# Graph convolution, linear attention and routed experts over 1250 nodes

A Trainium2 kernel in raw Bass, and a series of changes to it. Each change is traced through the code, then its result is given.

The kernel runs a graph layer over 1250 nodes of width 512: edge aggregation, linear attention, layer normalization and routing to eight experts. Each engine has its own program, ordered against the others by named semaphores; `psum_plan` gives nearly every PSUM use a bank, a fill count and the readers that must finish before the bank is refilled. Most large products use a high and a low `F32R` tile per operand, where ACT writes the high part and the vector engine or Pool subtracts to get the low part. Adjacency counts are built in 13 blocks of 98 nodes by matmuls of one-hot tiles `HOT_S` and `HOT_D`, with trip counts read from `tab`, and `BEHIND` places attention work behind the blocks. SBUF tensors sit at fixed offsets and many share bytes, so a semaphore must order the last reader of one before the first writer of the next.

## The inputs

The reference program's inputs, by name, type and shape:

~~~text
x: float32 [1250, 512]
src: int32 [20000]
dst: int32 [20000]
L0_gnn_W1: float32 [512, 512]
L0_gnn_b1: float32 [512]
L0_gnn_W2: float32 [512, 512]
L0_gnn_b2: float32 [512]
L0_mix_Wq: float32 [512, 512]
L0_mix_Wk: float32 [512, 512]
L0_mix_Wv: float32 [512, 512]
L0_mix_W1: float32 [512, 512]
L0_mix_W2: float32 [512, 512]
L0_ffn_gate_weight: float32 [1, 512, 8]
L0_ffn_experts: float32 [8, 512, 512]
~~~

## The kernel

This version passes the check below. Parts that the changes do not touch are left out, as marked.

~~~python
from contextlib import ExitStack
import numpy as np
import concourse.bass as bass
from concourse import mybir
ALU = mybir.AluOpType
ACT = mybir.ActivationFunctionType
F32 = mybir.dt.float32
F32R = mybir.dt.float32r
BF16 = mybir.dt.bfloat16
F16 = mybir.dt.float16
I32 = mybir.dt.int32
U32 = mybir.dt.uint32
I8 = mybir.dt.int8
AX = mybir.AxisListType.X
N, D, E = 1250, 512, 20000
NE, TOPK = 8, 1250 // 8
TT = 125
NT = N // TT
C = D // 128
ET = 125
NE_T = E // ET
UN = 3
DB = 98
NB = -(-N // DB)
NPAD = NB * DB
SPANS = [(0, 4), (4, 8), (8, NB)]
EXACT = 4096.0
LN_EPS, CLIP_EPS, SINKHORN = 1e-5, 1e-6, 8
SLOT = TOPK // 2
NS = NE * 2
SHIFTS = [27, 23, 19, 15, 11, 7, 3, 0]
KB = 1024
BEHIND = ([[("context", 2 * b), ("context", 2 * b + 1)] for b in range(5)]
          + [[], [("values", 0)]]
          + [[("attend", i) for i in part] for part in ((0, 1), (2, 3), (4, 5), (6, 7), (8,), (9,))])
def psum_plan():
    uses, filled, readers, turn = {}, [0] * 8, [[] for _ in range(8)], {}
    def use(name, banks, *read_by):
        k = turn.get(banks, 0)
        turn[banks] = k + 1
        b = banks[k % len(banks)]
        uses[name] = (b, filled[b] + 1, readers[b])
        filled[b] += 1
        readers[b] = list(read_by)
    low, high, every = (0, 1, 2, 3), (4, 5, 6, 7), tuple(range(8))
    use("bounds", (0,), ("blen_ready", 1))
    for i in range(NT):
        use(f"xt{i}", high, ("xth_ready", i + 1), ("xtl_ready", i + 1))
    use("bases", (1,), ("tab_ready", 1))
    for i in range(NT):
        use(f"k{i}", low, ("k_stored", i + 1), ("kmax_step", i + 1))
    for i in range(NT):
        if i == 4:
            use("kmt", (4,), ("diag_ready", 1))
        if i == 7:
            use("kmb", (4,), ("k_shift", NT))
        use(f"q{i}", (5, 6, 7), ("rmax_ready", i + 1), ("q_exp", i + 1))
# ... lines 58 to 103 left out
def gps_block(nc, x_in, src_t, dst_t, dst_in, gW1T, gb1, gW2T, gb2, WqT, WkT, Wv, mW1, mW2T,
              gate_w, experts, out):
    plan = psum_plan()
    scratch = nc.dram_tensor("scratch", [N, 2 * D], F32).ap()
    with ExitStack() as ctx:
        base = nc.sbuf_base + (-nc.sbuf_base) % 32
        def at(name, shape, dt, off):
            return nc.alloc_sbuf_tensor_at(name, shape, dt, offset=base + int(off))
        areas = {"a": [int(162.5 * KB), 168 * KB], "b": [204 * KB, int(207.8 * KB)],
                 "c": [148 * KB, 160 * KB]}
        def small(name, shape, dt, area):
            size = int(np.prod(shape[1:])) * mybir.dt.size(dt)
            off = areas[area][0]
            areas[area][0] += size + (-size) % 32
            assert areas[area][0] <= areas[area][1], (name, areas[area])
            return at(name, shape, dt, off)
        def sem(name):
            return ctx.enter_context(nc.semaphore(name))
        X = at("X", [128, NT, D], F32, 0)
        XNH = at("XNH", [128, NT, D], F32R, 20 * KB)
        XNL = at("XNL", [128, NT, D], F32R, 40 * KB)
        H1H = at("H1H", [128, NT, D], F32R, 20 * KB)
        H1L = at("H1L", [128, NT, D], F32R, 40 * KB)
        XTH = at("XTH", [128, C, N], F32R, 60 * KB)
        XTL = at("XTL", [128, C, N], F32R, 80 * KB)
        EH = at("EH", [128, 4, D], F32R, 60 * KB)
        EL = at("EL", [128, 4, D], F32R, 68 * KB)
        TH = at("TH", [128, C, D], F32R, 60 * KB)
        TL = at("TL", [128, C, D], F32R, 68 * KB)
        QTH = at("QTH", [128, 2, C, TT + 3], F32R, 60 * KB)
        QTL = at("QTL", [128, 2, C, TT + 3], F32R, 64 * KB)
        VPH = at("VPH", [128, C, D], F32R, 76 * KB)
        VPL = at("VPL", [128, C, D], F32R, 84 * KB)
        HOT_S = at("HOT_S", [128, UN, N], BF16, 92 * KB)
        HOT_D = at("HOT_D", [128, UN, DB], BF16, 99.375 * KB)
        ZH = at("ZH", [128, C, N], F32R, 60 * KB)
        ZL = at("ZL", [128, C, N], F32R, 80 * KB)
        WKH = at("WKH", [128, C, D], F32R, 100 * KB)
        WKL = at("WKL", [128, C, D], F32R, 108 * KB)
        W1H = at("W1H", [128, C, D], F32R, 100 * KB)
        W1L = at("W1L", [128, C, D], F32R, 108 * KB)
        WVH = at("WVH", [128, C, D], F32R, 100 * KB)
        WVL = at("WVL", [128, C, D], F32R, 108 * KB)
        WQH = at("WQH", [128, C, D], F32R, 116 * KB)
        WQL = at("WQL", [128, C, D], F32R, 124 * KB)
        MPH = at("MPH", [128, C, D], F32R, 116 * KB)
        MPL = at("MPL", [128, C, D], F32R, 124 * KB)
        XF = at("XF", [128, NT, D], F32, 132 * KB)
        K = at("K", [128, NT, D], F32, 132 * KB)
        RAW_C = at("RAW_C", [128, C, D], F32, 152 * KB)
        AT = at("AT", [128, NB, NT, DB], F32R, 100 * KB)
        AL = at("AL", [128, NB, NT, DB], I8, 150 * KB)
        RAW_A = at("RAW_A", [128, C, D], F32, 168 * KB)
        RAW_B = at("RAW_B", [128, C, D], F32, 176 * KB)
        KMAX = at("KMAX", [128, D], F32, 186 * KB)
        Q = at("Q", [128, NT, D], F32, 168 * KB)
        W2H = at("W2H", [128, C, D], F32R, 188 * KB)
        W2L = at("W2L", [128, C, D], F32R, 196 * KB)
        CPH = at("CPH", [128, C, D], F32R, 188 * KB)
        CPL = at("CPL", [128, C, D], F32R, 196 * KB)
        DROW = at("DROW", [128, 2, ET], I32, 40 * KB)
        EDGE = at("EDGE", [128, 2, NE_T], I32, 41 * KB)
        grp = at("grp", [128, 2, 2], F32, 43 * KB)
        blk = at("blk", [128, 2], F32, 43 * KB + 32)
        blh = at("blh", [128, 7], F32, 43 * KB + 64)
        dg2 = at("dg2", [128, 2, NE_T], F32, 44 * KB)
        gio = at("gio", [128, 3, NE_T], F32, 46 * KB)
        bw = at("bw", [128, 4, NE_T], F32, 48 * KB)
        G1H = at("G1H", [128, C, D], F32R, 168 * KB)
        G1L = at("G1L", [128, C, D], F32R, 176 * KB)
        AC = at("AC", [128, 2, 5, DB], F32R, 184 * KB)
        G2H = at("G2H", [128, C, D], F32R, 188 * KB)
        G2L = at("G2L", [128, C, D], F32R, 196 * KB)
        RAW_G1 = at("RAW_G1", [128, C, D], F32, 188 * KB)
        drow = at("drow", [128, N], F32, 196 * KB)
        RAW_G2 = at("RAW_G2", [128, C, D], F32, 168 * KB)
        Y = at("Y", [128, NT, D], F32, 100 * KB)
        YT = at("YT", [128, 2, C, TT + 3], F32, 144 * KB)
        YX = at("YX", [128, 12, 2, D], F32, 60 * KB)
        FTH = at("FTH", [128, 2, C, SLOT + 2], F32R, 112 * KB)
        FTL = at("FTL", [128, 2, C, SLOT + 2], F32R, 115 * KB)
        FO = at("FO", [128, 4, D], F32, 52 * KB)
        WEH = [at(f"WEH{s}", [128, C, D], F32R, o * KB) for s, o in enumerate((20, 36, 120))]
        WEL = [at(f"WEL{s}", [128, C, D], F32R, (o + 8) * KB) for s, o in enumerate((20, 36, 120))]
        RAW_E = at("RAW_E", [128, C, D], F32, 136 * KB)
        GREP = at("GREP", [128, NT, 128], F32, 168 * KB)
        GT = at("GT", [128, N], F32, 173 * KB)
        RANK = at("RANK", [128, N], F32, 178 * KB)
        M_GT = at("M_GT", [128, N], BF16, 183 * KB)
        M_EQ = at("M_EQ", [128, N], BF16, 185.5 * KB)
        M_TIE = at("M_TIE", [128, N], BF16, 188 * KB)
        M_SEL = at("M_SEL", [128, N], BF16, 190.5 * KB)
        ROUTE = at("ROUTE", [128, NT, NS * SLOT], BF16, 168 * KB)
        ident = small("ident", [128, 128], F32, "a")
        ones = small("ones", [128, 128], F32, "a")
        tri = small("tri", [128, 128], F32, "a")
        iota = small("iota", [128, NPAD], F16, "a")
        srcf = small("srcf", [128, NE_T + UN], F32, "a")
        ndst = small("ndst", [128, NE_T + UN], F32, "a")
        diag = small("diag", [128, C, 128], F32, "b")
        ESUM = at("ESUM", [128, D], F32, 204 * KB)
        bias = at("bias", [128, D], F32, 204 * KB)
        stat = small("stat", [128, NT, 6], F32, "b")
        mv = small("mv", [128, NT, 2], F32, "b")
        rstd = small("rstd", [128, 4, NT], F32, "b")
# ... lines 209 to 240 left out
        PS = [ctx.enter_context(nc.psum_tensor(f"ps{b}", [128, 512], F32)) for b in range(8)]
        def view(name, chunks=C):
            return PS[plan[name][0]].rearrange("p (c t) -> p c t", c=chunks)
        full = [sem(f"bank_full{b}") for b in range(8)]
        ld_x = [sem(f"ld_x{n}") for n in range(5)]
        loads = {n: sem(f"ld_{n}") for n in ("edges", "w1", "w2", "wk", "wq", "wv", "b1", "b2", "g1",
                                             "g2", "gate", "exp")}
        done = {n: sem(n) for n in (
            "consts rconsts w_hi w_lo el_split dve_chain pool_chain var_ready sqrt_ready xf_ready xnh_ready "
            "xnl_ready xth_ready xtl_ready grp_ready blen_ready tab_ready mph_ready mpl_ready "
            "far_step k_stored kmax_step diag_ready rmax_ready q_exp q_ready k_shift k_exp eh_ready el_ready "
            "esum_ready krs_ready e_used xm_added vph_ready vpl_ready th_ready tl_ready cph_ready "
            "cpl_ready zero_ready adj_full adj_hi adj_lo qth_ready qtl_ready qp_added flag_in "
            "flag_ready zh_ready zl_ready ac_ready ac_used degrow_ready deg_ready t_ready h1h_ready "
            "h1l_ready x_final y_ready var2_ready sqrt2_ready yt_ready yt_used p_ready grep_ready "
            "gt_ready ind_ready prefix_ready msel_ready rowtot_ready route_ready idx_ready st_scratch "
            "st_out fth_ready ftl_ready fo_ready").split()}
        gathered = [sem(f"gathered{j}") for j in range(NS)]
        scattered = [sem(f"scattered{s}") for s in range(4)]
        hot_src = [sem(f"hot_src{s}") for s in range(UN)]
        hot_dst = [sem(f"hot_dst{s}") for s in range(UN)]
        hot_used = [sem(f"hot_used{s}") for s in range(UN)]
        splits = [(RAW_A, WKH, WKL, "wk"), (RAW_B, WQH, WQL, "wq"), (RAW_C, W2H, W2L, "w2"),
                  (RAW_C, W1H, W1L, "w1"), (RAW_C, WVH, WVL, "wv"), (RAW_G1, G1H, G1L, "g1"),
                  (RAW_G2, G2H, G2L, "g2")]
        NW = len(splits)
        order = {s[3]: n + 1 for n, s in enumerate(splits)}
        def reads(eng, name):
            eng.wait_ge(full[plan[name][0]], plan[name][1])
        block = ctx.enter_context(nc.Block())
        @block.sync
        def _(sp):
            def rows(w):
                return w.rearrange("(c p) f -> p c f", p=128)
            def tiles(a, i, n=1):
                return a[TT * i:TT * (i + n), :].rearrange("(i p) f -> p i f", p=TT)
            for n in range(5):
                sp.dma_start(X[0:TT, 2 * n:2 * n + 2, :], tiles(x_in, 2 * n, 2)).then_inc(ld_x[n], 16)
            sp.dma_start(DROW[0:NE_T // 2], dst_in).then_inc(loads["edges"], 16)
            sp.dma_start(EDGE[0:ET, 0, :], src_t).then_inc(loads["edges"], 16)
            sp.dma_start(EDGE[0:ET, 1, :], dst_t).then_inc(loads["edges"], 16)
            sp.dma_start(RAW_A[:], rows(WkT)).then_inc(loads["wk"], 16)
            sp.dma_start(RAW_B[:], rows(WqT)).then_inc(loads["wq"], 16)
# ... lines 284 to 319 left out
        def _(pool):
            count = [0]
            def link(ins):
                count[0] += 1
                ins.then_inc(done["pool_chain"], 1)
                pool.wait_ge(done["pool_chain"], count[0])
# ... lines 326 to 339 left out
            nc.gpsimd.iota(iota[:], [[1, NPAD]], base=0, channel_multiplier=0,
                           allow_small_or_imprecise_dtypes=True).then_inc(done["consts"], 1)
            def split_lo(n, raw, hi, lo):
                pool.wait_ge(done["w_hi"], n)
                nc.gpsimd.tensor_tensor(lo[:], raw[:], hi[:].bitcast(F32), ALU.subtract).then_inc(done["w_lo"], 1)
            for i in range(NT):
                if i == 0:
                    split_lo(order["wk"], *splits[0][:3])
                    pool.wait_ge(done["tab_ready"], 1)
                if i == 3:
                    split_lo(order["wq"], *splits[1][:3])
                if i == 6:
                    split_lo(order["w2"], *splits[2][:3])
                pool.wait_ge(done["xnh_ready"], i + 1)
                nc.gpsimd.tensor_tensor(XNL[0:TT, i, :], XF[0:TT, i, :], XNH[0:TT, i, :].bitcast(F32),
                                        ALU.subtract).then_inc(done["xnl_ready"], 1)
            for n in (order["w1"], order["wv"]):
                split_lo(n, *splits[n - 1][:3])
            for i in range(NT):
                pool.wait_ge(done["k_exp"], i + 1)
                if i == 0:
                    link(nc.gpsimd.tensor_copy(ESUM[0:TT, :], K[0:TT, 0, :]))
                elif i < NT - 1:
                    link(nc.gpsimd.tensor_tensor(ESUM[0:TT, :], ESUM[0:TT, :], K[0:TT, i, :], ALU.add))
                else:
                    nc.gpsimd.tensor_tensor(ESUM[0:TT, :], ESUM[0:TT, :], K[0:TT, i, :],
                                            ALU.add).then_inc(done["esum_ready"], 1)
            split_lo(6, *splits[5][:3])
            split_lo(7, *splits[6][:3])
            reads(pool, f"z2_2_{C - 1}")
            link(nc.gpsimd.affine_select(out=blkones[:].rearrange("p (e c) -> p e c", c=16),
                                         in_=ones[:].rearrange("p (e c) -> p e c", c=16),
                                         pattern=[[-16, NE], [0, 16]], compare_op=ALU.is_ge, fill=0.0,
                                         base=0, channel_multiplier=1))
# ... lines 374 to 385 left out
            link(nc.gpsimd.memset(reset[:, :, 0:1], 0.0))
            nc.gpsimd.iota(tid[:, 0, :], [[TT, NT]], base=1, channel_multiplier=1).then_inc(done["rconsts"], 1)
            for e in range(3):
                split_lo(NW + e + 1, RAW_E, WEH[e], WEL[e])
            pool.wait_ge(done["st_scratch"], 2 * 16 * NT)
            pool.wait_ge(done["idx_ready"], 1)
            def gather(j):
                nc.gpsimd.indirect_dma_start(
                    out=YX[0:SLOT, j % 12].rearrange("p a f -> p (a f)"), out_offset=None, in_=scratch,
                    in_offset=bass.IndirectOffsetOnAxis(ap=idx[0:SLOT, 0, j:j + 1].bitcast(U32), axis=0)).then_inc(gathered[j], 16)
            for j in range(12):
                gather(j)
# ... lines 398 to 407 left out
        def _(pe):
            def opens(name):
                for what, value in plan[name][2]:
                    pe.wait_ge(done[what], value)
                return PS[plan[name][0]]
            def closes(name, ins):
                ins.then_inc(full[plan[name][0]], 1)
            def product(name, ps, stationary, moving, chunks, between=None):
                pairs = [(a, b, c) for c in range(chunks) for a, b in ((0, 0), (0, 1), (1, 0))]
                for n, (a, b, c) in enumerate(pairs):
                    if n == 1 and between is not None:
                        between()
                    mm = pe.matmul(ps, stationary[a](c), moving[b](c), start=(n == 0), stop=(n == len(pairs) - 1))
                closes(name, mm)
            def block_of(t, f, w=128, off=0):
                return lambda c: t[:, c, f * w + off:(f + 1) * w + off]
            def rows_of(t):
                return lambda c: t[:, c, :]
# ... lines 426 to 442 left out
            def tile_product(name, i, wh, wl):
                product(name, opens(name)[0:TT, :], (block_of(XTH, i, TT), block_of(XTL, i, TT)), (rows_of(wh), rows_of(wl)), C)
# ... lines 445 to 472 left out
            def context(i):
                pe.wait_ge(done["el_ready"], i + 1)
                for c in range(C):
                    ps = opens(f"tt{c}") if i == 0 else PS[plan[f"tt{c}"][0]]
                    f = slice(128 * c, 128 * (c + 1))
                    pe.matmul(ps[:], XNH[0:TT, i, f], EH[0:TT, i % 4, :], start=(i == 0), stop=False)
                    pe.matmul(ps[:], XNH[0:TT, i, f], EL[0:TT, i % 4, :], start=False, stop=False)
                    mm = pe.matmul(ps[:], XNL[0:TT, i, f], EH[0:TT, i % 4, :], start=False, stop=(i == NT - 1))
                    if i == NT - 1:
                        closes(f"tt{c}", mm)
                    elif c == C - 1:
                        mm.then_inc(done["e_used"], 1)
            def values(_):
                pe.wait_ge(done["esum_ready"], 1)
                ps = opens("ks")
                for c in range(C):
                    mm = pe.matmul(ps[:, c:c + 1], ESUM[0:TT, 128 * c:128 * (c + 1)], ones[0:TT, 0:1], start=True, stop=True)
                closes("ks", mm)
                pe.wait_ge(done["tl_ready"], C)
                pe.wait_ge(done["vpl_ready"], C)
                for c in range(C):
                    product(f"cp{c}", opens(f"cp{c}")[:], (block_of(TH, c), block_of(TL, c)), (rows_of(VPH), rows_of(VPL)), C)
                turn_q(0)
            def turn_q(i):
                pe.wait_ge(done["q_ready"], i + 1)
                opens(f"qt{i}")
                for c in range(C):
                    mm = pe.transpose(view(f"qt{i}")[:, c, 0:TT], Q[0:TT, i, 128 * c:128 * (c + 1)], ident[0:TT, 0:TT])
                closes(f"qt{i}", mm)
            def attend(i):
                if i + 1 < NT:
                    turn_q(i + 1)
                pe.wait_ge(done["qtl_ready"], i + 1)
                if i == 0:
                    pe.wait_ge(done["cpl_ready"], C)
                product(f"qp{i}", opens(f"qp{i}")[0:TT, :],
                        (lambda c: QTH[:, i % 2, c, 0:TT], lambda c: QTL[:, i % 2, c, 0:TT]), (rows_of(CPH), rows_of(CPL)), C)
            for b in range(4, 8):
                opens(f"adj{b}")
            pe.wait_ge(done["tab_ready"], 1)
            pe.wait_ge(done["zero_ready"], 1)
            for s in range(UN):
                pe.sem_inc(hot_used[s], 1)
            for b in range(NB):
# ... lines 517 to 520 left out
                def add_zero(h, **flags):
                    return pe.matmul(half[h][0:TT, 0:5 * DB], zero[0:1, 0:TT], iota[0:1, 0:5 * DB], skip_group_check=True, **flags)
                for h in range(2):
                    add_zero(h, start=True, stop=False)
                first = pe.value_load(tab[0:1, 0, b:b + 1], min_val=0, max_val=NB * NE_T)
                end = pe.value_load(tab[0:1, 0, b + 1:b + 2], min_val=1, max_val=NB * NE_T)
                with pe.Fori(first, end) as n:
                    for s in range(UN):
                        pe.wait_ge(hot_dst[s], n + 1)
                        pe.wait_ge(hot_src[s], n + 1)
                        for k in range(NT):
                            mm = pe.matmul(half[k // 5][0:TT, (k % 5) * DB:(k % 5 + 1) * DB], HOT_S[0:ET, s, TT * k:TT * (k + 1)],
                                           HOT_D[0:ET, s, :], start=False, stop=False, skip_group_check=True)
                        mm.then_inc(hot_used[s], 1)
                for h in range(2):
                    mm = add_zero(h, start=False, stop=True)
# ... lines 537 to 542 left out
            large = pe.value_load(flag[0:1, 0:1], min_val=0, max_val=1)
            def aggregate(layer, hi, lo):
                for ch, (b0, b1) in enumerate(SPANS):
                    w = (b1 - b0) * DB
                    names = [f"z{layer}_{ch}_{f}" for f in range(C)] + ([f"deg{ch}"] if layer == 1 else [])
                    def operands(k, f):
                        if f == C:
                            return [onesr[0:TT, :]]
                        return [t[0:TT, k, 128 * f:128 * (f + 1)] for t in (hi, lo)]
                    def place(f):
                        return PS[plan[names[f]][0]][0:(2 if f == C else 128), 0:w]
# ... lines 554 to 572 left out
            def dense(name, i, wh, wl):
                product(name, opens(name)[0:TT, :], (block_of(ZH, i, TT), block_of(ZL, i, TT)), (rows_of(wh), rows_of(wl)), C)
# ... lines 575 to 589 left out
            def turn_y(i):
                pe.wait_ge(done["y_ready"], i + 1)
                opens(f"yt{i}")
                for c in range(C):
                    mm = pe.transpose(view(f"yt{i}")[:, c, 0:TT], Y[0:TT, i, 128 * c:128 * (c + 1)], ident[0:TT, 0:TT])
                closes(f"yt{i}", mm)
            def logits(i):
                pe.wait_ge(done["yt_ready"], i + 1)
                for c in range(C):
                    mm = pe.matmul(PS[plan["logits"][0]][0:TT, NE * i:NE * (i + 1)], YT[:, i % 2, c, 0:TT], gw[:, c, :],
                                   start=(c == 0), stop=(c == C - 1))
                if i == NT - 1:
                    closes("logits", mm)
                else:
                    mm.then_inc(done["yt_used"], 1)
# ... lines 605 to 659 left out
        def _(act):
            def copy(o, i, **kw):
                return nc.scalar.activation(o, i, ACT.Copy, **kw)
            def split_hi(n, raw, hi, load, value=16):
                act.wait_ge(loads[load], value)
                copy(hi[:], raw[:]).then_inc(done["w_hi"], 1)
            def split_named(name):
                n = order[name] - 1
                split_hi(n, splits[n][0], splits[n][1], name)
# ... lines 669 to 686 left out
            for i in range(NT):
# ... lines 688 to 691 left out
                nc.scalar.activation(Q[0:TT, i, :], ps[0:TT, :], ACT.Exp, bias=rmax[0:TT, i:i + 1],
                                     accum_out=rsum[0:TT, 0, i:i + 1]).then_inc(done["q_exp"], 1)
            for c in range(C):
                reads(act, f"mp{c}")
                copy(MPH[:, c, :], PS[plan[f"mp{c}"][0]][:]).then_inc(done["mph_ready"], 1)
            split_named("wv")
            for i in range(NT):
                act.wait_ge(done["k_shift"], i + 1)
                nc.scalar.activation(K[0:TT, i, :], K[0:TT, i, :], ACT.Exp).then_inc(done["k_exp"], 1)
            for c in range(C):
                reads(act, f"vp{c}")
                copy(VPH[:, c, :], PS[plan[f"vp{c}"][0]][:]).then_inc(done["vph_ready"], 1)
            def round_exp(i):
                if i < NT:
                    act.wait_ge(done["k_exp"], i + 1)
                    if i >= 4:
                        act.wait_ge(done["e_used"], i - 3)
                    copy(EH[0:TT, i % 4, :], K[0:TT, i, :]).then_inc(done["eh_ready"], 1)
            def block_counts(b):
                act.wait_ge(done["adj_full"], b + 1)
                for h in range(2):
                    src = PS[4 + 2 * (b % 2) + h][0:TT, 0:5 * DB]
                    ins = nc.scalar.activation(AT[0:TT, b, 5 * h:5 * h + 5, :].rearrange("p k d -> p (k d)"), src, ACT.Copy,
                                               accum_out=odeg[0:TT, h, b:b + 1])
                ins.then_inc(done["adj_hi"], 1)
            def round_q(i):
                reads(act, f"qt{i}")
                if i >= 2:
                    reads(act, f"qp{i - 2}")
                copy(QTH[:, i % 2, :, 0:TT], view(f"qt{i}")[:, :, 0:TT]).then_inc(done["qth_ready"], 1)
            for i in range(4):
                round_exp(i)
            act.wait_ge(done["tab_ready"], 1)
            for b in range(NB):
                first = act.value_load(tab[0:1, 0, b:b + 1], min_val=0, max_val=NB * NE_T)
                end = act.value_load(tab[0:1, 0, b + 1:b + 2], min_val=1, max_val=NB * NE_T)
                behind = act.value_load(tab[0:1, 1, b:b + 1], min_val=-UN * NB * NE_T, max_val=NE_T)
                with act.Fori(first, end) as n:
                    for s in range(UN):
                        col = nc.s_assert_within(UN * n + behind + s, 0, NE_T + UN - 1,
                                                 skip_runtime_bounds_check_because="lo + UN (n - first) < hi + UN")
                        act.wait_ge(hot_used[s], n + 1)
                        nc.scalar.activation(HOT_D[0:ET, s, :], iota[0:ET, DB * b:DB * (b + 1)], ACT.Abs,
                                             bias=ndst[0:ET, bass.ds(col, 1)]).then_inc(done["far_step"], 1)
                        act.wait_ge(done["far_step"], UN * n + s + 1)
                        nc.scalar.activation(HOT_D[0:ET, s, :], HOT_D[0:ET, s, :], ACT.Relu, scale=-1.0,
                                             bias=ones[0:ET, 0:1]).then_inc(hot_dst[s], 1)
                if b >= 1:
                    block_counts(b - 1)
                if b < 5:
                    round_exp(2 * b + 4)
                    round_exp(2 * b + 5)
                if b == 5:
                    for c in range(C):
                        reads(act, f"tt{c}")
                        copy(TH[:, c, :], PS[plan[f"tt{c}"][0]][:]).then_inc(done["th_ready"], 1)
                if b == 6:
                    act.wait_ge(done["krs_ready"], 1)
                    for c in range(C):
                        reads(act, f"cp{c}")
                        copy(CPH[:, c, :], PS[plan[f"cp{c}"][0]][:], scale=krs[:, 1, c:c + 1]).then_inc(done["cph_ready"], 1)
                    round_q(0)
                for what, i in BEHIND[b]:
# ... lines 755 to 759 left out
            def z_hi(layer):
                for ch, (b0, b1) in enumerate(SPANS):
                    c0, w = b0 * DB, min(b1 * DB, N) - b0 * DB
                    for f in range(C):
                        name = f"z{layer}_{ch}_{f}"
                        reads(act, name)
                        if layer == 2 and ch == f == 0:
                            reads(act, f"h{NT - 1}")
                        copy(ZH[:, f, c0:c0 + w], PS[plan[name][0]][:, 0:w]).then_inc(done["zh_ready"], 1)
            z_hi(1)
            for i in range(NT):
                act.wait_ge(done["t_ready"], i + 1)
                nc.scalar.activation(H1H[0:TT, i, :], PS[plan[f"h{i}"][0]][0:TT, :], ACT.Relu).then_inc(done["h1h_ready"], 1)
            act.wait_ge(done["w_lo"], order["g1"])
            split_named("g2")
            z_hi(2)
            def split_expert(e):
                if e >= 3:
                    reads(act, f"fo{2 * (e - 3) + 1}")
                split_hi(NW + e, RAW_E, WEH[e % 3], "exp", 16 * (e + 1))
            def copy_yt(i):
                reads(act, f"yt{i}")
                if i >= 2:
                    act.wait_ge(done["yt_used"], i - 1)
                copy(YT[:, i % 2, :, 0:TT], view(f"yt{i}")[:, :, 0:TT]).then_inc(done["yt_ready"], 1)
            split_expert(0)
            for p in range(NT // 2):
                for i in range(max(2 * p - 7, 0), 2 * p - 5):
                    copy_yt(i)
                act.wait_ge(done["var2_ready"], p + 1)
                nc.scalar.activation(rstd[0:TT, 1, 2 * p:2 * p + 2], rstd[0:TT, 0, 2 * p:2 * p + 2],
                                     ACT.Sqrt).then_inc(done["sqrt2_ready"], 1)
            for i in range(NT - 7, NT):
                copy_yt(i)
            split_expert(1)
            split_expert(2)
            for h in range(3):
                reads(act, f"gt{h}")
                n = min(4, NT - 4 * h)
                copy(GT[:, TT * 4 * h:TT * (4 * h + n)].rearrange("p (i t) -> p i t", i=n),
                     view(f"gt{h}")[:, 0:n, 0:TT]).then_inc(done["gt_ready"], 1)
            for j in range(NS):
                reads(act, f"ft{j}")
                if j >= 2:
                    reads(act, f"fo{j - 2}")
                copy(FTH[:, j % 2, :, 0:SLOT], view(f"ft{j}")[:, :, 0:SLOT]).then_inc(done["fth_ready"], 1)
                if j % 2 == 1 and j // 2 + 2 < NE and j >= 3:
                    split_expert(j // 2 + 2)
        @block.vector
        def _(dve):
            V = nc.vector
            count = [0]
            def link(ins):
                count[0] += 1
                ins.then_inc(done["dve_chain"], 1)
                dve.wait_ge(done["dve_chain"], count[0])
            def after(name, value):
                dve.wait_ge(done[name], value)
            def ps_of(name):
                return PS[plan[name][0]]
            t = slice(0, TT)
            def variance(w, signal):
                V.tensor_scalar(rstd[t, 0, w], mv[t, w, 1], LN_EPS, None, ALU.add).then_inc(done[signal], 1)
            def inverse_root(w):
                link(V.reciprocal(rstd[t, 2, w], rstd[t, 1, w]))
                link(V.tensor_tensor(rstd[t, 3, w], rstd[t, 2, w], rstd[t, 2, w], ALU.mult))
                link(V.tensor_tensor(rstd[t, 3, w], rstd[t, 3, w], rstd[t, 0, w], ALU.mult))
                link(V.tensor_scalar(rstd[t, 3, w], rstd[t, 3, w], -0.5, 1.5, ALU.mult, ALU.add))
                link(V.tensor_tensor(rstd[t, 2, w], rstd[t, 2, w], rstd[t, 3, w], ALU.mult))
# ... lines 829 to 839 left out
            for i in range(NT):
                V.tensor_scalar(XF[0:TT, i, :], X[0:TT, i, :], mv[0:TT, i, 0:1], rstd[0:TT, 2, i:i + 1],
                                ALU.subtract, ALU.mult).then_inc(done["xf_ready"], 1)
            G = NE_T // 2
            dve.wait_ge(loads["edges"], 48)
# ... lines 845 to 848 left out
            V.memset(zero[:], 0.0).then_inc(done["zero_ready"], 1)
            for n in range(2):
                for h in range(2):
                    ins = V.tensor_scalar(dg2[0:G, n, G * h:G * (h + 1)], ident[0:G, 0:G], grp[0:G, n, h:h + 1], None, ALU.mult)
            ins.then_inc(done["grp_ready"], 1)
            V.memset(srcf[0:ET, NE_T:NE_T + UN], -1.0)
            V.memset(ndst[0:ET, NE_T:NE_T + UN], 1.0)
            V.tensor_copy(srcf[0:ET, 0:NE_T], EDGE[0:ET, 0, :])
            V.tensor_scalar(ndst[0:ET, 0:NE_T], EDGE[0:ET, 1, :], -1.0, None, ALU.mult)
            reads(dve, "bounds")
            ps = ps_of("bounds")
            b_ = slice(0, NB)
            link(V.tensor_scalar(bw[b_, 0, :], ps[b_, 0:NE_T], blk[b_, 1:2], None, ALU.is_le))
            link(V.scalar_tensor_tensor(bw[b_, 1, :], ps[b_, NE_T:2 * NE_T], blk[b_, 0:1], bw[b_, 0, :], ALU.is_ge, ALU.mult))
            V.tensor_tensor(bw[b_, 2, :], bw[b_, 1, :], gio[b_, 0, :], ALU.mult)
            link(V.tensor_tensor(bw[b_, 3, :], bw[b_, 1, :], gio[b_, 1, :], ALU.mult))
            V.tensor_reduce(blh[b_, 2:3], bw[b_, 2, :], AX, ALU.max)
            link(V.tensor_reduce(blh[b_, 3:4], bw[b_, 3, :], AX, ALU.max))
            link(V.tensor_scalar(blh[b_, 4:5], blh[b_, 3:4], -1.0, float(NE_T), ALU.mult, ALU.add))
            link(V.tensor_scalar(blh[b_, 1:2], blh[b_, 4:5], float(NE_T - 1), None, ALU.min))
            link(V.scalar_tensor_tensor(blh[b_, 5:6], blh[b_, 1:2], 1.0, blh[b_, 2:3], ALU.add, ALU.max))
            link(V.tensor_tensor(blh[b_, 6:7], blh[b_, 5:6], blh[b_, 1:2], ALU.subtract))
            V.tensor_scalar(bw[b_, 0, :], gio[b_, 2, :], blh[b_, 6:7], None, ALU.is_lt, ALU.add,
                            accum_out=blh[b_, 0:1]).then_inc(done["blen_ready"], 1)
            for i in range(NT):
                after("xth_ready", i + 1)
                V.tensor_tensor(XTL[:, :, TT * i:TT * (i + 1)], view(f"xt{i}")[:, :, 0:TT],
                                XTH[:, :, TT * i:TT * (i + 1)].bitcast(F32), ALU.subtract).then_inc(done["xtl_ready"], 1)
            reads(dve, "bases")
            ps = ps_of("bases")
            link(V.tensor_copy(tab[0:1, 0, 0:NB + 1], ps[0:1, 0:NB + 1]))
            V.scalar_tensor_tensor(tab[0:1, 1, 0:NB], tab[0:1, 0, 0:NB], -float(UN), ps[0:1, 32:32 + NB], ALU.mult,
                                   ALU.add).then_inc(done["tab_ready"], 1)
            after("tab_ready", 1)
            for i in range(NT):
                after("k_stored", i + 1)
                ps = ps_of(f"k{i}")[0:TT, :]
                if i == 0:
                    V.tensor_copy(KMAX[0:TT, :], ps).then_inc(done["kmax_step"], 1)
                else:
                    after("kmax_step", i)
                    V.tensor_tensor(KMAX[0:TT, :], ps, KMAX[0:TT, :], ALU.max).then_inc(done["kmax_step"], 1)
            def q_scale(i):
                after("q_exp", i + 1)
                link(V.reciprocal(rsum[0:TT, 1, i:i + 1], rsum[0:TT, 0, i:i + 1]))
                V.tensor_scalar(Q[0:TT, i, :], Q[0:TT, i, :], rsum[0:TT, 1, i:i + 1], None, ALU.mult).then_inc(done["q_ready"], 1)
            def shift(i):
                if i == 0:
                    reads(dve, "kmb")
                after("k_stored", i + 1)
                V.tensor_tensor(K[0:TT, i, :], K[0:TT, i, :], ps_of("kmb")[0:TT, :], ALU.subtract).then_inc(done["k_shift"], 1)
            for i in range(NT):
                reads(dve, f"q{i}")
                V.tensor_reduce(rmax[0:TT, i:i + 1], ps_of(f"q{i}")[0:TT, :], AX, ALU.max, negate=True).then_inc(done["rmax_ready"], 1)
                if i == 3:
                    reads(dve, "kmt")
                    link(V.tensor_reduce(kmt[:], view("kmt")[:, :, 0:TT], AX, ALU.max))
                    for c in range(C):
                        ins = V.tensor_scalar(diag[:, c, :], ident[:], kmt[:, c:c + 1], None, ALU.mult)
                    ins.then_inc(done["diag_ready"], 1)
                if i >= 1:
                    q_scale(i - 1)
# ... lines 911 to 913 left out
            for c in range(C):
                after("mph_ready", c + 1)
                V.tensor_tensor(MPL[:, c, :], ps_of(f"mp{c}")[:], MPH[:, c, :].bitcast(F32), ALU.subtract).then_inc(done["mpl_ready"], 1)
            for i in range(NT):
                if i + 2 < NT:
                    shift(i + 2)
                reads(dve, f"xm{i}")
                after("xf_ready", i + 1)
                V.tensor_tensor(X[0:TT, i, :], ps_of(f"xm{i}")[0:TT, :], X[0:TT, i, :], ALU.add).then_inc(done["xm_added"], 1)
            for c in range(C):
                after("vph_ready", c + 1)
                V.tensor_tensor(VPL[:, c, :], ps_of(f"vp{c}")[:], VPH[:, c, :].bitcast(F32), ALU.subtract).then_inc(done["vpl_ready"], 1)
            def exp_left(i):
                if i < NT:
                    after("eh_ready", i + 1)
                    V.tensor_tensor(EL[0:TT, i % 4, :], K[0:TT, i, :], EH[0:TT, i % 4, :].bitcast(F32), ALU.subtract).then_inc(done["el_ready"], 1)
            for i in range(4):
                exp_left(i)
            def counts_left(b):
                after("adj_hi", b + 1)
                for h in range(2):
                    src = PS[4 + 2 * (b % 2) + h][0:TT, 0:5 * DB].rearrange("p (k d) -> p k d", k=5)
                    ins = V.tensor_tensor(AL[0:TT, NB - 1 - b, 5 * h:5 * h + 5, :], src,
                                          AT[0:TT, b, 5 * h:5 * h + 5, :].bitcast(F32), ALU.subtract)
                ins.then_inc(done["adj_lo"], 1)
            def add_attention(i):
                reads(dve, f"qp{i}")
                V.tensor_tensor(X[0:TT, i, :], ps_of(f"qp{i}")[0:TT, :], X[0:TT, i, :], ALU.add).then_inc(done["qp_added"], 1)
            def q_left(i):
                after("qth_ready", i + 1)
                V.tensor_tensor(QTL[:, i % 2, :, 0:TT], view(f"qt{i}")[:, :, 0:TT], QTH[:, i % 2, :, 0:TT].bitcast(F32),
                                ALU.subtract).then_inc(done["qtl_ready"], 1)
            after("xm_added", NT)
            for b in range(NB):
                first = dve.value_load(tab[0:1, 0, b:b + 1], min_val=0, max_val=NB * NE_T)
                end = dve.value_load(tab[0:1, 0, b + 1:b + 2], min_val=1, max_val=NB * NE_T)
                behind = dve.value_load(tab[0:1, 1, b:b + 1], min_val=-UN * NB * NE_T, max_val=NE_T)
                with dve.Fori(first, end) as n:
                    for s in range(UN):
                        col = nc.s_assert_within(UN * n + behind + s, 0, NE_T + UN - 1,
                                                 skip_runtime_bounds_check_because="lo + UN (n - first) < hi + UN")
                        dve.wait_ge(hot_used[s], n + 1)
                        V.tensor_scalar(HOT_S[0:ET, s, :], iota[0:ET, 0:N], srcf[0:ET, bass.ds(col, 1)], None,
                                        ALU.is_equal).then_inc(hot_src[s], 1)
                if b >= 1:
                    counts_left(b - 1)
                if b < 5:
                    exp_left(2 * b + 4)
                    exp_left(2 * b + 5)
                if b == 5:
                    for c in range(C):
                        after("th_ready", c + 1)
                        V.tensor_tensor(TL[:, c, :], ps_of(f"tt{c}")[:], TH[:, c, :].bitcast(F32), ALU.subtract).then_inc(done["tl_ready"], 1)
                if b == 6:
                    reads(dve, "ks")
                    link(V.reciprocal(krs[:, 0, :], ps_of("ks")[:, 0:C]))
                    V.tensor_scalar(krs[:, 1, :], krs[:, 0, :], float(D) ** -0.5, None, ALU.mult).then_inc(done["krs_ready"], 1)
                    for c in range(C):
                        after("cph_ready", c + 1)
                        V.scalar_tensor_tensor(CPL[:, c, :], ps_of(f"cp{c}")[:], krs[:, 1, c:c + 1], CPH[:, c, :].bitcast(F32),
                                               ALU.mult, ALU.subtract).then_inc(done["cpl_ready"], 1)
                    q_left(0)
                for what, i in BEHIND[b]:
# ... lines 977 to 983 left out
            link(V.tensor_reduce(many[0:TT, 0:1], odeg[0:TT], mybir.AxisListType.XY, ALU.add))
            V.tensor_scalar(many[0:TT, 1:2], many[0:TT, 0:1], EXACT, None, ALU.is_gt).then_inc(done["flag_in"], 1)
            reads(dve, "flag")
            V.tensor_scalar(flag[0:1, 0:1], ps_of("flag")[0:1, 0:1], 0.5, None, ALU.is_gt).then_inc(done["flag_ready"], 1)
# ... lines 988 to 1026 left out
            def layernorm_of(p):
                after("sqrt2_ready", p + 1)
                inverse_root(slice(2 * p, 2 * p + 2))
                for i in (2 * p, 2 * p + 1):
                    V.tensor_scalar(Y[0:TT, i, :], X[0:TT, i, :], mv[0:TT, i, 0:1], rstd[0:TT, 2, i:i + 1],
                                    ALU.subtract, ALU.mult).then_inc(done["y_ready"], 1)
# ... lines 1033 to 1134 left out
_OUT = ((N, D), "float32")
def kernel(**inputs):
# ... lines 1137 to 1140 left out
    def tr(name):
        return _np.ascontiguousarray(_np.asarray(inputs[name]).T)
    def edges(name):
        return _np.ascontiguousarray(_np.asarray(inputs[name]).reshape(NE_T, ET).T)
# ... lines 1145 to 1155 left out
    for name, a in host.items():
        a = _np.ascontiguousarray(a)
        arrays[f"in_{name}"] = a
        args.append(nc.dram_tensor(f"in_{name}", a.shape, _mybir.dt.from_np(a.dtype), kind="ExternalInput").ap())
    out = nc.dram_tensor("out_x", _OUT[0], _mybir.dt.float32, kind="ExternalOutput").ap()
# ... lines 1161 to 1164 left out
~~~

## The check

Each version is built for the chip and then run in the instruction-level simulator with its race detector on. The run must end, and the outputs must be finite and agree with the reference within bounds. A version can fail by a data race (a PSUM bank conflict among them), a semaphore race, a deadlock, NaN or inf, wrong values, a read of memory that it has not written, or a refusal by the build. The simulator fills memory that was never written with NaN and refuses most reads of bytes that still belong to an earlier tile.

## Change 1, to the kernel above

~~~diff
--- before.py
+++ after.py
@@ -199,7 +199,7 @@
         tri = small("tri", [128, 128], F32, "a")
         iota = small("iota", [128, NPAD], F16, "a")
         srcf = small("srcf", [128, NE_T + UN], F32, "a")
-        ndst = small("ndst", [128, NE_T + UN], F32, "a")
+        dstf = small("dstf", [128, NE_T + UN], F32, "a")
         diag = small("diag", [128, C, 128], F32, "b")
         ESUM = at("ESUM", [128, D], F32, 204 * KB)
         bias = at("bias", [128, D], F32, 204 * KB)
@@ -248,7 +248,7 @@
         done = {n: sem(n) for n in (
             "consts rconsts w_hi w_lo el_split dve_chain pool_chain var_ready sqrt_ready xf_ready xnh_ready "
             "xnl_ready xth_ready xtl_ready grp_ready blen_ready tab_ready mph_ready mpl_ready "
-            "far_step k_stored kmax_step diag_ready rmax_ready q_exp q_ready k_shift k_exp eh_ready el_ready "
+            "k_stored kmax_step diag_ready rmax_ready q_exp q_ready k_shift k_exp eh_ready el_ready "
             "esum_ready krs_ready e_used xm_added vph_ready vpl_ready th_ready tl_ready cph_ready "
             "cpl_ready zero_ready adj_full adj_hi adj_lo qth_ready qtl_ready qp_added flag_in "
             "flag_ready zh_ready zl_ready ac_ready ac_used degrow_ready deg_ready t_ready h1h_ready "
@@ -257,8 +257,7 @@
             "st_out fth_ready ftl_ready fo_ready").split()}
         gathered = [sem(f"gathered{j}") for j in range(NS)]
         scattered = [sem(f"scattered{s}") for s in range(4)]
-        hot_src = [sem(f"hot_src{s}") for s in range(UN)]
-        hot_dst = [sem(f"hot_dst{s}") for s in range(UN)]
+        hot = [sem(f"hot{s}") for s in range(UN)]
         hot_used = [sem(f"hot_used{s}") for s in range(UN)]
         splits = [(RAW_A, WKH, WKL, "wk"), (RAW_B, WQH, WQL, "wq"), (RAW_C, W2H, W2L, "w2"),
                   (RAW_C, W1H, W1L, "w1"), (RAW_C, WVH, WVL, "wv"), (RAW_G1, G1H, G1L, "g1"),
@@ -355,7 +354,7 @@
                                         ALU.subtract).then_inc(done["xnl_ready"], 1)
             for n in (order["w1"], order["wv"]):
                 split_lo(n, *splits[n - 1][:3])
-            for i in range(NT):
+            def add_exp(i):
                 pool.wait_ge(done["k_exp"], i + 1)
                 if i == 0:
                     link(nc.gpsimd.tensor_copy(ESUM[0:TT, :], K[0:TT, 0, :]))
@@ -364,6 +363,8 @@
                 else:
                     nc.gpsimd.tensor_tensor(ESUM[0:TT, :], ESUM[0:TT, :], K[0:TT, i, :],
                                             ALU.add).then_inc(done["esum_ready"], 1)
+            for i in range(NT):
+                add_exp(i)
             split_lo(6, *splits[5][:3])
             split_lo(7, *splits[6][:3])
             reads(pool, f"z2_2_{C - 1}")
@@ -526,8 +527,7 @@
                 end = pe.value_load(tab[0:1, 0, b + 1:b + 2], min_val=1, max_val=NB * NE_T)
                 with pe.Fori(first, end) as n:
                     for s in range(UN):
-                        pe.wait_ge(hot_dst[s], n + 1)
-                        pe.wait_ge(hot_src[s], n + 1)
+                        pe.wait_ge(hot[s], n + 1)
                         for k in range(NT):
                             mm = pe.matmul(half[k // 5][0:TT, (k % 5) * DB:(k % 5 + 1) * DB], HOT_S[0:ET, s, TT * k:TT * (k + 1)],
                                            HOT_D[0:ET, s, :], start=False, stop=False, skip_group_check=True)
@@ -721,27 +721,14 @@
                 copy(QTH[:, i % 2, :, 0:TT], view(f"qt{i}")[:, :, 0:TT]).then_inc(done["qth_ready"], 1)
             for i in range(4):
                 round_exp(i)
-            act.wait_ge(done["tab_ready"], 1)
             for b in range(NB):
-                first = act.value_load(tab[0:1, 0, b:b + 1], min_val=0, max_val=NB * NE_T)
-                end = act.value_load(tab[0:1, 0, b + 1:b + 2], min_val=1, max_val=NB * NE_T)
-                behind = act.value_load(tab[0:1, 1, b:b + 1], min_val=-UN * NB * NE_T, max_val=NE_T)
-                with act.Fori(first, end) as n:
-                    for s in range(UN):
-                        col = nc.s_assert_within(UN * n + behind + s, 0, NE_T + UN - 1,
-                                                 skip_runtime_bounds_check_because="lo + UN (n - first) < hi + UN")
-                        act.wait_ge(hot_used[s], n + 1)
-                        nc.scalar.activation(HOT_D[0:ET, s, :], iota[0:ET, DB * b:DB * (b + 1)], ACT.Abs,
-                                             bias=ndst[0:ET, bass.ds(col, 1)]).then_inc(done["far_step"], 1)
-                        act.wait_ge(done["far_step"], UN * n + s + 1)
-                        nc.scalar.activation(HOT_D[0:ET, s, :], HOT_D[0:ET, s, :], ACT.Relu, scale=-1.0,
-                                             bias=ones[0:ET, 0:1]).then_inc(hot_dst[s], 1)
                 if b >= 1:
                     block_counts(b - 1)
                 if b < 5:
                     round_exp(2 * b + 4)
                     round_exp(2 * b + 5)
                 if b == 5:
+                    reads(act, f"tt{C - 1}")
                     for c in range(C):
                         reads(act, f"tt{c}")
                         copy(TH[:, c, :], PS[plan[f"tt{c}"][0]][:]).then_inc(done["th_ready"], 1)
@@ -852,9 +839,9 @@
                     ins = V.tensor_scalar(dg2[0:G, n, G * h:G * (h + 1)], ident[0:G, 0:G], grp[0:G, n, h:h + 1], None, ALU.mult)
             ins.then_inc(done["grp_ready"], 1)
             V.memset(srcf[0:ET, NE_T:NE_T + UN], -1.0)
-            V.memset(ndst[0:ET, NE_T:NE_T + UN], 1.0)
+            V.memset(dstf[0:ET, NE_T:NE_T + UN], -1.0)
             V.tensor_copy(srcf[0:ET, 0:NE_T], EDGE[0:ET, 0, :])
-            V.tensor_scalar(ndst[0:ET, 0:NE_T], EDGE[0:ET, 1, :], -1.0, None, ALU.mult)
+            V.tensor_copy(dstf[0:ET, 0:NE_T], EDGE[0:ET, 1, :])
             reads(dve, "bounds")
             ps = ps_of("bounds")
             b_ = slice(0, NB)
@@ -953,8 +940,10 @@
                         col = nc.s_assert_within(UN * n + behind + s, 0, NE_T + UN - 1,
                                                  skip_runtime_bounds_check_because="lo + UN (n - first) < hi + UN")
                         dve.wait_ge(hot_used[s], n + 1)
+                        V.tensor_scalar(HOT_D[0:ET, s, :], iota[0:ET, DB * b:DB * (b + 1)], dstf[0:ET, bass.ds(col, 1)], None,
+                                        ALU.is_equal)
                         V.tensor_scalar(HOT_S[0:ET, s, :], iota[0:ET, 0:N], srcf[0:ET, bass.ds(col, 1)], None,
-                                        ALU.is_equal).then_inc(hot_src[s], 1)
+                                        ALU.is_equal).then_inc(hot[s], 1)
                 if b >= 1:
                     counts_left(b - 1)
                 if b < 5:
~~~

The change moves the building of `HOT_D` from the scalar engine's loop to the vector engine, signals both one-hot tiles through one semaphore `hot[s]`, and adds a wait on the last `tt` bank before the `TH` copies. Two things are to be checked: whether the increment of `hot[s]` also covers the `HOT_D` write, and whether `context` has finished reading `EH` before `TH` overwrites it.

In one trip, slot `s` gets two vector instructions: the `HOT_D` comparison over 98 columns, without an increment, then the `HOT_S` comparison over 1250 columns with `.then_inc(hot[s], 1)`. The Trainium skill's page on PSUM states that VectorE's queue is strict FIFO, that an engine-attached increment fires on completion, and that matmuls complete in program order. The increment therefore follows both writes. Each trip adds one, and `pe.wait_ge(hot[s], n + 1)` asks for one per trip. `dve.wait_ge(hot_used[s], n + 1)` stands ahead of both writes, so reuse of the slot is held too.

`EH` and `TH` both start at 60 KB, with 2 KB per slot or chunk. `context(9)` reads slot 9 % 4 = 1 for every `c`, so `TH[:, 1, :]` lies on bytes needed until its twelfth matmul. That matmul carries the increment of `closes(f"tt{c}", mm)` for `c` = 3. `reads(act, f"tt{C - 1}")` waits for it before the first `TH` copy. The vector engine's reads of `EH` end before `el_ready` 10, which `context(9)` awaits, so no reader of `EH` remains.

Verdict: it passes the check.

Result: the version passed the check.

## Change 2, on top of change 1

~~~diff
--- before.py
+++ after.py
@@ -257,7 +257,8 @@
             "st_out fth_ready ftl_ready fo_ready").split()}
         gathered = [sem(f"gathered{j}") for j in range(NS)]
         scattered = [sem(f"scattered{s}") for s in range(4)]
-        hot = [sem(f"hot{s}") for s in range(UN)]
+        hot_src = [sem(f"hot_src{s}") for s in range(UN)]
+        hot_dst = [sem(f"hot_dst{s}") for s in range(UN)]
         hot_used = [sem(f"hot_used{s}") for s in range(UN)]
         splits = [(RAW_A, WKH, WKL, "wk"), (RAW_B, WQH, WQL, "wq"), (RAW_C, W2H, W2L, "w2"),
                   (RAW_C, W1H, W1L, "w1"), (RAW_C, WVH, WVL, "wv"), (RAW_G1, G1H, G1L, "g1"),
@@ -363,8 +364,20 @@
                 else:
                     nc.gpsimd.tensor_tensor(ESUM[0:TT, :], ESUM[0:TT, :], K[0:TT, i, :],
                                             ALU.add).then_inc(done["esum_ready"], 1)
-            for i in range(NT):
-                add_exp(i)
+            for b in range(NB):
+                first = pool.value_load(tab[0:1, 0, b:b + 1], min_val=0, max_val=NB * NE_T)
+                end = pool.value_load(tab[0:1, 0, b + 1:b + 2], min_val=1, max_val=NB * NE_T)
+                behind = pool.value_load(tab[0:1, 1, b:b + 1], min_val=-UN * NB * NE_T, max_val=NE_T)
+                with pool.Fori(first, end) as n:
+                    for s in range(UN):
+                        col = nc.s_assert_within(UN * n + behind + s, 0, NE_T + UN - 1,
+                                                 skip_runtime_bounds_check_because="lo + UN (n - first) < hi + UN")
+                        pool.wait_ge(hot_used[s], n + 1)
+                        nc.gpsimd.tensor_scalar(HOT_D[0:ET, s, :], iota[0:ET, DB * b:DB * (b + 1)], dstf[0:ET, bass.ds(col, 1)],
+                                                None, ALU.is_equal).then_inc(hot_dst[s], 1)
+                if b < 5:
+                    add_exp(2 * b)
+                    add_exp(2 * b + 1)
             split_lo(6, *splits[5][:3])
             split_lo(7, *splits[6][:3])
             reads(pool, f"z2_2_{C - 1}")
@@ -527,7 +540,8 @@
                 end = pe.value_load(tab[0:1, 0, b + 1:b + 2], min_val=1, max_val=NB * NE_T)
                 with pe.Fori(first, end) as n:
                     for s in range(UN):
-                        pe.wait_ge(hot[s], n + 1)
+                        pe.wait_ge(hot_dst[s], n + 1)
+                        pe.wait_ge(hot_src[s], n + 1)
                         for k in range(NT):
                             mm = pe.matmul(half[k // 5][0:TT, (k % 5) * DB:(k % 5 + 1) * DB], HOT_S[0:ET, s, TT * k:TT * (k + 1)],
                                            HOT_D[0:ET, s, :], start=False, stop=False, skip_group_check=True)
@@ -940,10 +954,8 @@
                         col = nc.s_assert_within(UN * n + behind + s, 0, NE_T + UN - 1,
                                                  skip_runtime_bounds_check_because="lo + UN (n - first) < hi + UN")
                         dve.wait_ge(hot_used[s], n + 1)
-                        V.tensor_scalar(HOT_D[0:ET, s, :], iota[0:ET, DB * b:DB * (b + 1)], dstf[0:ET, bass.ds(col, 1)], None,
-                                        ALU.is_equal)
                         V.tensor_scalar(HOT_S[0:ET, s, :], iota[0:ET, 0:N], srcf[0:ET, bass.ds(col, 1)], None,
-                                        ALU.is_equal).then_inc(hot[s], 1)
+                                        ALU.is_equal).then_inc(hot_src[s], 1)
                 if b >= 1:
                     counts_left(b - 1)
                 if b < 5:
~~~

The change moves the building of `HOT_D` from the vector engine to the Pool engine, with its own semaphore `hot_dst`, and interleaves the `add_exp` calls with the Pool loop. Two things are to be checked: whether `tab`, `iota` and `dstf` are complete before Pool reads them, and whether `add_exp` has finished reading `K` before `block_counts` writes the part of `AT` that overlaps it.

Ahead of its `XNL` work Pool executes `pool.wait_ge(done["tab_ready"], 1)`. The vector engine raises `tab_ready` on the write of row 1 of `tab`; row 0 is written before it under `link`, and the `dstf` memset and copy precede the whole `bounds` chain of `link` waits. `iota` is written by Pool itself, on all 128 partitions. That write raises `consts`, and the vector engine waits for `consts` before it raises `tab_ready`, so Pool's wait for `tab_ready` covers the write too. All three inputs are complete, and `pool.wait_ge(hot_used[s], n + 1)` stands ahead of each `HOT_D` write.

`K` starts at 132 KB, 32768 bytes above `AT`. A block of `AT` takes 10 * 98 * 4 = 3920 bytes, so block 8, from 31360 to 35280, is the first to touch `K`. ACT writes it in pass `b` = 9. In pass 6 ACT waits for `krs_ready`, which follows `reads(dve, "ks")`; `values` fills `ks` only after `esum_ready`, raised by `add_exp(9)` in Pool pass 4. Pool passes 0 to 4 need blocks that precede `("values", 0)`, so the wait is met, and every Pool read of `K` ends first.

Verdict: it passes the check.

Result: the version passed the check.

## Change 3, to the kernel above

~~~diff
--- before.py
+++ after.py
@@ -789,7 +789,10 @@
                 act.wait_ge(done["var2_ready"], p + 1)
                 nc.scalar.activation(rstd[0:TT, 1, 2 * p:2 * p + 2], rstd[0:TT, 0, 2 * p:2 * p + 2],
                                      ACT.Sqrt).then_inc(done["sqrt2_ready"], 1)
-            for i in range(NT - 7, NT):
+                if p >= 3:
+                    copy_yt(2 * (p - 3))
+                    copy_yt(2 * (p - 3) + 1)
+            for i in range(4, NT):
                 copy_yt(i)
             split_expert(1)
             split_expert(2)
~~~

The change adds two `copy_yt` calls after the `Sqrt` activation for `p >= 3` and starts the trailing `copy_yt` loop at 4. Two things are to be checked: whether the added calls' waits on `yt` banks and `yt_used` can be met before the next `sqrt2_ready` increment, and whether `copy_yt` runs exactly once for each `i`, so that `yt_ready` counts match what `logits` waits for.

The added calls are `copy_yt(0)` and `copy_yt(1)` at `p` = 3, and `copy_yt(2)` and `copy_yt(3)` at `p` = 4. Their tiles need `y_ready` 1 to 4, from `layernorm_of(0)` and `layernorm_of(1)`, which wait for `sqrt2_ready` 1 and 2. Four `Sqrt` activations precede the first pair and five the second. The old trip `p` = 4 already copies tiles 1 and 2 ahead of the fifth `Sqrt`. These waits close no circle.

The leading loop `for i in range(max(2 * p - 7, 0), 2 * p - 5)` remains: tile 0 at `p` = 3, tiles 1 and 2 at `p` = 4. ACT's order becomes 0, Sqrt, 0, 1, then 1, 2, Sqrt, 2, 3, then 4 to 9: thirteen copies for ten tiles. The two copies of tile 1 are adjacent and both write `YT[:, 1]`. The second waits for a bank count already reached, and `if i >= 2` skips `yt_used`, so nothing orders the two writes.

The surplus also raises `yt_ready` to 2 before tile 1 is copied, releasing `logits(1)` early. The adjacent writes need no further step by another engine to meet, whereas that read also needs TensorE to arrive there.

Verdict: it fails with a data race.

Result: the version failed with a data race.

~~~text
RaceCondition: Single-core race (core 0)
WRITE(YT_108) without proper synchronization with prior op WRITE(YT_108) which is Activation instruction #540, but this WRITE is only synchronized with Activation instructions through #537.
Prior Instruction I-5900 : ACT Activation wait:S[bank_full5]>=12 out=[dt.float32@YT_108_set+512:[[1024, 128], [128, 4], [1, 125]]] in=[dt.float32@ps5_set:[[512, 128], [128, 4], [1, 125]], 0, 1, 0] func=ActivationFunctionType.Copy  update:S[yt_ready]++1
Current Instruction I-5902 : ACT Activation wait:S[bank_full5]>=12 out=[dt.float32@YT_108_set+512:[[1024, 128], [128, 4], [1, 125]]] in=[dt.float32@ps5_set:[[512, 128], [128, 4], [1, 125]], 0, 1, 0] func=ActivationFunctionType.Copy  update:S[yt_ready]++1
~~~

## Change 4, on top of change 2

~~~diff
--- before.py
+++ after.py
@@ -742,7 +742,6 @@
                     round_exp(2 * b + 4)
                     round_exp(2 * b + 5)
                 if b == 5:
-                    reads(act, f"tt{C - 1}")
                     for c in range(C):
                         reads(act, f"tt{c}")
                         copy(TH[:, c, :], PS[plan[f"tt{c}"][0]][:]).then_inc(done["th_ready"], 1)
~~~

The change removes the scalar engine's wait on the last `tt` bank ahead of the loop that copies the `tt` banks into `TH`. Two things are to be checked: whether each remaining `reads(act, f"tt{c}")` covers the last matmul into its own bank, and whether the matmuls of `context(9)` have finished reading an `EH` slot before a `TH` chunk is written over it.

In `context(9)` the branch `if i == NT - 1` attaches `closes(f"tt{c}", mm)` to the third matmul of each `c`. That is the last matmul of the `tt{c}` sum, and matmuls complete in program order. The remaining `reads(act, f"tt{c}")` ahead of each copy therefore finds that bank's full sum, so each copy's PSUM source is covered.

`EH` and `TH` both start at 60 KB, and a slot or chunk is 512 four-byte values, so `TH[:, c, :]` covers `EH` slot `c`. `context(9)` reads slot 9 % 4 = 1 for all four values of `c`. TensorE closes `tt0`, then `tt1`, and still has six matmuls for `tt2` and `tt3`, four of which stream `EH[0:TT, 1, :]`.

ACT writes chunk 0 after `tt0`, over a slot last used by `context(8)`. After `tt1` it writes `TH[:, 1, :]` over slot 1, having waited for nothing from `tt2` or `tt3`. The later matmuls then read `EH` in bytes that now belong to `TH`, and on a chip `TH` values could enter their sums.

Verdict: it reads memory that it has not written, or goes out of bounds.

Result: the version read memory that it had not written, or went out of bounds.

~~~text
RuntimeError: Attempt to read data for sbuf tensor EH_56 (id: 13) accessed memory that's potentially conflicting with
  - TH_58 (line 111, 
~~~

## Change 5, on top of change 1

~~~diff
--- before.py
+++ after.py
@@ -719,14 +719,16 @@
                 if i >= 2:
                     reads(act, f"qp{i - 2}")
                 copy(QTH[:, i % 2, :, 0:TT], view(f"qt{i}")[:, :, 0:TT]).then_inc(done["qth_ready"], 1)
-            for i in range(4):
-                round_exp(i)
+            for c in range(C):
+                reads(act, f"vp{c}")
+                copy(VPH[:, c, :], PS[plan[f"vp{c}"][0]][:]).then_inc(done["vph_ready"], 1)
+                round_exp(c)
             for b in range(NB):
                 if b >= 1:
                     block_counts(b - 1)
-                if b < 5:
-                    round_exp(2 * b + 4)
-                    round_exp(2 * b + 5)
+                if 1 <= b < 4:
+                    round_exp(2 * b + 2)
+                    round_exp(2 * b + 3)
                 if b == 5:
                     reads(act, f"tt{C - 1}")
                     for c in range(C):
~~~

The change places copies of the `vp` banks into `VPH` beside the first four `round_exp` calls and issues `round_exp` 4 to 9 in blocks 1 to 3. Two things are to be checked: whether each `VPH` chunk is written once, with `vph_ready` counting those writes, before its readers start, and whether the waits on `adj_full`, `eh_ready` and `e_used` around `round_exp(4)` form no cycle.

Right after the `k_exp` loop ACT already runs `for c in range(C):` with `reads(act, f"vp{c}")` and the copy into `VPH`, and the diff leaves that loop in place. The new loop repeats the four copies, so `vph_ready` runs to 8. Take `c` = 1. The `VPL` subtraction waits for `vph_ready` 2, met by the old loop, then reads the bank of `vp1` and `VPH[:, 1, :]`. Between its two copies of `vp1`, ACT waits for fills of `vp2`, `vp3`, `vp0` and `vp1` and for its own `k_exp` 1; none is a count of `vpl_ready`.

ACT and the vector engine thus read one bank on the same partitions with nothing ordering them. The Trainium skill's PSUM page counts this as a collision, reads against reads included. Rewriting `VPH[:, 1, :]` under that subtraction is a second fault, but the same ACT instruction reads the bank before it writes.

`round_exp(4)` stands behind the wait of `block_counts(0)` for `adj_full` 1 and itself waits for `e_used` 1. Block 0's tiles precede `exp_left(4)`, and `context(0)` awaits `el_ready` 1, not 5, so no circle forms there.

Verdict: it fails with a data race.

Result: the version failed with a data race.

~~~text
PsumBankConflict: PSUM bank conflict (core 0): Activation READ(ps7) and the earlier DVE READ(ps7) both use PSUM bank 7, partitions 0-31, and nothing orders them: the earlier instruction is DVE instruction #142 and engine Activation is only synchronized with DVE instructions through #141. Two engines may not access one 2048-byte PSUM bank within the same 32-partition quadrant at the same time, reads included and whether or not their bytes overlap (here partitions 0-127 on DVE and 0-127 on Activation): the bank is one single-ported RAM per partition and the hardware does not arbitrate. On trn2 the NEFF runs to completion and NRT reports TRAINIUM_NC_ERROR_TYPE_PSUM_COLLISION (NRT_EXEC_COMPLETED_WITH_ERR, code 1004), a colliding read can return corrupted data and a colliding Activation or DVE write is mostly dropped; measured for every pairing of a PE write, an Activation read or write and a DVE read or write in one block, clean across quadrants and across banks. Order the two with a semaphore wait, or put them on different banks. (neuron-cc's scheduler fences such pairs, in a pass concourse does not run; Tile serializes the accesses to each PSUM bank.)
[cut]
~~~
